# A change to a kernel

A Trainium2 kernel in raw Bass. Each change is traced through the code before it is run; then its result is given, and at the end why.

## The inputs

From the reference program:

~~~python
kernel_name = 'mk_macaron_d2_jaxref_r4_4fc705'
~~~

The reference program's inputs, by name, type and shape:

~~~text
L0_attn_x: float32 [4, 1024, 256]
L0_attn_Wqkv: float32 [768, 256]
L0_attn_bqkv: float32 [768]
L0_attn_Wpre: float32 [16, 16]
L0_attn_Wpost: float32 [16, 16]
L0_attn_Wout: float32 [256, 256]
L0_attn_bout: float32 [256]
L0_ffn_Wr: float32 [256, 8]
L0_ffn_br: float32 [8]
L0_ffn_W_up: float32 [4, 256, 682]
L0_ffn_b_up: float32 [4, 682]
L0_ffn_W_down: float32 [8, 682, 256]
L0_ffn_b_down: float32 [8, 256]
L1_attn_w_qkv: float32 [256, 768]
L1_attn_proj_matrix: float32 [16, 16, 64]
L1_attn_w_out: float32 [256, 256]
L1_attn_b_out: float32 [256]
L1_ffn_W_r: float32 [256, 256]
L1_ffn_W_k: float32 [256, 256]
L1_ffn_W_v: float32 [256, 256]
L1_ffn_mu_r: float32 [256]
L1_ffn_mu_k: float32 [256]
~~~

## The kernel

This version passes the check below. Parts that the changes do not touch are left out, as marked.

~~~python
import math
from contextlib import ExitStack, contextmanager
import concourse.bass as bass
from concourse import mybir
P = 128
ALU = mybir.AluOpType
ACT = mybir.ActivationFunctionType
F32 = mybir.dt.float32
BF16 = mybir.dt.bfloat16
I32 = mybir.dt.int32
AX_X = mybir.AxisListType.X
BATCH, SEQ, DIM = 4, 1024, 256
KC = DIM // P
TILES = BATCH * SEQ // P
# ... lines 15 to 20 left out
def chain(engine, sem):
    count = [0]
    def link(instruction):
        count[0] += 1
        instruction.then_inc(sem, 1)
        engine.wait_ge(sem, count[0])
    return link
# ... lines 28 to 30 left out
    def sem(n):
        taken.append(nc.alloc_semaphore(name=f"{name}_{n}"))
        return taken[-1]
# ... lines 34 to 36 left out
def layernorm_stats(nc, g, name, x_in=None, copies=()):
    with ExitStack() as ctx:
        sem = ctx.enter_context(stage_semaphores(nc, name))
        x_in_done = [sem(f"x_in{b}") for b in range(BATCH)]
# ... lines 41 to 45 left out
        block = ctx.enter_context(nc.Block())
        per = TILES // BATCH
        @block.sync
        def _(sp):
            if x_in is not None:
                for b in range(BATCH):
                    sp.dma_start(g.x[:, b * per:(b + 1) * per, :],
                                 x_in[b * SEQ:(b + 1) * SEQ, :].rearrange("(t p) d -> p t d", p=P)).then_inc(x_in_done[b], 16)
            for to, source in copies:
                sp.dma_start(to, source).then_inc(copied, 16)
            if copies:
                sp.wait_ge(copied, 16 * len(copies))
        @block.vector
        def _(dve):
            nc.vector.memset(g.minus_half[:, :], -0.5).then_inc(half_set, 1)
            for t in range(TILES):
                if x_in is not None and t % per == 0:
# ... lines 63 to 68 left out
            nc.vector.tensor_scalar(g.var_eps[:, :], g.aggr[:, :, 1], LN_EPS, None, ALU.add).then_inc(variance_ready, 1)
# ... lines 70 to 75 left out
def residual(nc, g, name):
    with ExitStack() as ctx:
        sb = lambda n, s, d=F32: ctx.enter_context(nc.sbuf_tensor(n, s, d))
# ... lines 79 to 85 left out
def store(nc, g, out):
    with ExitStack() as ctx:
        sem = ctx.enter_context(stage_semaphores(nc, "out"))
        stored = sem("x_stored")
        block = ctx.enter_context(nc.Block())
        @block.sync
        def _(sp):
            per = TILES // BATCH
            for b in range(BATCH):
                sp.dma_start(out[b * SEQ:(b + 1) * SEQ, :].rearrange("(t p) d -> p t d", p=P),
                             g.x[:, b * per:(b + 1) * per, :]).then_inc(stored, 16)
            sp.wait_ge(stored, 16 * BATCH)
def channel_mix(nc, g, name, w_r, w_k, w_v, mu_r, mu_k, x_in=None):
    layernorm_stats(nc, g, f"{name}_ln", x_in)
    with ExitStack() as ctx:
        sb = lambda n, s, d=F32: ctx.enter_context(nc.sbuf_tensor(f"{name}_{n}", s, d))
        ps = lambda n, s: ctx.enter_context(nc.psum_tensor(f"{name}_{n}", s, F32))
        sem = ctx.enter_context(stage_semaphores(nc, name))
# ... lines 104 to 114 left out
        psT = ps("psT", [P, KC, CHUNK])
        psR = ps("psR", [P, CT, DIM])
        psK = ps("psK", [P, KC, CHUNK])
        psV = ps("psV", [P, CT, DIM])
# ... lines 119 to 133 left out
        block = ctx.enter_context(nc.Block())
# ... lines 135 to 142 left out
        def _(sp):
            for n, wt in enumerate((w_r, w_k, w_v)):
                sp.dma_start(w[:, n], wt.rearrange("(c p) d -> p c d", p=P)).then_inc(weights_in, 16)
            for n, m in enumerate((mu_r, mu_k)):
                sp.dma_start(mu[:, n, :], m).then_inc(weights_in, 16)
        @block.vector
        def _(dve):
            def normalise(n):
                for t in range(CT):
                    tile = n * CT + t
                    last = nc.vector.tensor_scalar(
                        xn[:, t, :], g.x[:, bass.ds(tile, 1), :].rearrange("p a d -> p (a d)"),
                        g.aggr[:, bass.ds(tile, 1), 0], g.rstd[:, bass.ds(tile, 1)], ALU.subtract, ALU.mult)
                last.then_inc(xn_ready, 1)
            def mix(n, slot):
                dve.wait_ge(diff_ready, n + 1)
                for m, mixed in enumerate((xr, xk)):
                    for c in range(KC):
                        last = nc.vector.scalar_tensor_tensor(
                            mixed[:, slot, c, :], diff[:, c, :], mu[:, m, c:c + 1], xT[:, slot, c, 0:CHUNK], ALU.mult, ALU.add)
# ... lines 163 to 186 left out
        def _(pool):
# ... lines 188 to 191 left out
            def step(n, slot, left):
# ... lines 193 to 198 left out
                xs = g.x[:, bass.ds(n * CT, CT), :]
                nc.gpsimd.tensor_tensor(xs, xs, delta[:, slot], ALU.add).then_inc(added, 1)
# ... lines 201 to 256 left out
HD = DIM // HEADS
# ... lines 258 to 270 left out
def talking_heads(nc, g, x_dram, w_qkv, b_qkv, w_pre, w_post, w_post_all, w_out, b_out, cos, sin, same_token):
    with ExitStack() as ctx:
        sb = lambda n, s, d=F32: ctx.enter_context(nc.sbuf_tensor(f"at_{n}", s, d))
        ps = lambda n, s: ctx.enter_context(nc.psum_tensor(f"at_{n}", s, F32))
        sem = ctx.enter_context(stage_semaphores(nc, "at"))
# ... lines 276 to 323 left out
        psL = ps("logits", [P, 2, SEQ])
        psM = ps("mixed", [P, 2, 512])
        psO = ps("o", [P, OC, P])
        psT = ps("misc", [P, 512])
        const_in = sem("const_in")
        const_ready = sem("const_ready")
# ... lines 330 to 332 left out
        x_in = sem("x_in")
# ... lines 334 to 373 left out
        block = ctx.enter_context(nc.Block())
# ... lines 375 to 396 left out
        def _(sp):
            bc = lambda a: a.partition_broadcast(P)
            for dst, src in ((wqkv[:, :, :], w_qkv.rearrange("(c p) d -> p c d", p=P)),
# ... lines 400 to 406 left out
                sp.dma_start(dst, src).then_inc(const_in, 16)
            for b in range(BATCH):
                rows = x_dram[bass.ds(b * SEQ, SEQ), :].rearrange("(t p) d -> p t d", p=P)
                sp.dma_start(x[:, :, :], rows).then_inc(x_in, 16)
                sp.wait_ge(x_ready, (b + 1) * BT)
                sp.dma_start(rows, x[:, :, :]).then_inc(x_out, 16)
                sp.wait_ge(x_out, (b + 1) * 16)
        @block.vector
        def _(dve):
# ... lines 416 to 419 left out
            nc.vector.memset(minus_half[:, :], -0.5).then_inc(const_ready, 1)
            dve.wait_ge(const_in, 16 * CONSTS)
            nc.vector.tensor_scalar(wpre[:, :, :], wpre[:, :, :], SCALE, None, ALU.mult).then_inc(const_ready, 1)
            nc.vector.tensor_tensor(wpost[:, :, :], wpost16[:, :].unsqueeze(2).broadcast_to([P, HEADS, GI]),
                                    samet[:, :].rearrange("p (g i) -> p g i", i=GI), ALU.mult).then_inc(const_ready, 1)
            nc.vector.memset(ones[:, :], 1.0).then_inc(const_ready, 1)
            nc.vector.memset(vmax[:, 3:4], 0.5).then_inc(const_ready, 1)
            nc.vector.tensor_reduce(wmax[:, :], wabs[:, :], AX_X, ALU.max, apply_absolute_value=True).then_inc(const_ready, 1)
            nc.vector.tensor_tensor(wsquare[:, :, :], wqkv[:, :, 2 * DIM:], wqkv[:, :, 2 * DIM:], ALU.mult).then_inc(const_ready, 1)
            nc.vector.tensor_reduce(vmax[:, 1:2], bqkv[:, 2 * DIM:], AX_X, ALU.max, apply_absolute_value=True).then_inc(const_ready, 1)
            dve.wait_ge(const_ready, 8)
            nc.vector.tensor_scalar(unscale[:, :], wmax[:, :], HEADS / A_MAX, 1e-30, ALU.mult, ALU.max).then_inc(const_ready, 1)
            dve.wait_ge(const_ready, 9)
            nc.vector.reciprocal(rescale[:, :], unscale[:, :]).then_inc(const_ready, 1)
            dve.wait_ge(const_ready, 10)
            nc.vector.tensor_scalar(wpost[:, :, :], wpost[:, :, :], rescale[:, 0:1], P_SCALE, ALU.mult, ALU.mult).then_inc(const_ready, 1)
# ... lines 436 to 438 left out
            nc.vector.tensor_scalar(vmax[:, 2:3], vmax[:, 2:3], DIM ** 0.5, vmax[:, 1:2], ALU.mult, ALU.add).then_inc(norm_ready, 1)
# ... lines 440 to 448 left out
            def high_q(b, k, slot):
                src = qT[:, :, bass.ds(k * GI, GI)].unsqueeze(2).broadcast_to([P, KC, HEADS, GI])
                weights = wpre[:, :, :].unsqueeze(3).broadcast_to([P, KC, HEADS, GI])
                dve.wait_ge(logits_done, free(b * GROUPS + k))
                nc.vector.tensor_tensor(q_hi[:, slot].rearrange("p c (g i) -> p c g i", i=GI), src, weights, ALU.mult).then_inc(q_hi_done, 1)
            def row_max(n, slot):
# ... lines 455 to 457 left out
                nc.vector.tensor_scalar(nbias[:, slot:slot + 1], nmax[:, slot:slot + 1], math.log(P_SCALE), None, ALU.add).then_inc(bias_done, 1)
# ... lines 459 to 468 left out
            def step(b, t, k, slot, left, after_tile):
# ... lines 470 to 473 left out
                for half in range(2):
# ... lines 475 to 477 left out
                    nc.vector.scalar_tensor_tensor(
                        a_lo[:, blocks, :, bass.ds(k * GI, GI)].rearrange("p j g i -> p (j g) i"),
                        psM[:, half, :].rearrange("p (j i) -> p j i", i=GI), 1 / P_SCALE,
                        a_hi[:, blocks, :, bass.ds(k * GI, GI)].rearrange("p j g i -> p (j g) i"),
# ... lines 482 to 486 left out
            with dve.Fori(0, BATCH) as b:
                dve.wait_ge(x_in, (b + 1) * 16)
# ... lines 489 to 495 left out
                nc.vector.tensor_scalar(var_eps[:, :], aggr[:, :, 1], LN_EPS, None, ALU.add).then_inc(var_ready, 1)
# ... lines 497 to 506 left out
                for t in range(BT):
# ... lines 508 to 511 left out
                    nc.vector.tensor_tensor(qkv[:, :], psL[:, t % 2, 0:3 * DIM], bqkv[:, :], ALU.add).then_inc(qkv_ready, 1)
                    dve.wait_ge(qkv_ready, m + 1)
                    qk = qkv[:, 0:2 * DIM].rearrange("p (h a f) -> p h a f", a=2, f=HALF)
                    c1 = cost[:, t, :].unsqueeze(1).broadcast_to([P, 2 * HEADS, HALF])
                    s1 = sint[:, t, :].unsqueeze(1).broadcast_to([P, 2 * HEADS, HALF])
# ... lines 517 to 523 left out
                    nc.vector.tensor_tensor(rot[:, :, 1, :], rot[:, :, 1, :], rope_a[:, :, 1, :], ALU.add).then_inc(rot_ready, 1)
# ... lines 525 to 535 left out
                for t in range(BT):
                    m = b * BT + t
                    nc.vector.tensor_tensor(x[:, t, :], x[:, t, :], bout[:, :], ALU.add).then_inc(biased, 1)
                    dve.wait_ge(biased, m + 1)
                    dve.wait_ge(out_done, m + 1)
                    nc.vector.tensor_tensor(x[:, t, :], x[:, t, :], psL[:, t % 2, 0:DIM], ALU.add).then_inc(x_ready, 1)
        @block.gpsimd
        def _(pool):
# ... lines 544 to 546 left out
            pool.wait_ge(const_ready, 11)
            pool.wait_ge(norm_ready, 1)
            nc.gpsimd.tensor_tensor(vmax[:, 2:3], vmax[:, 0:1], vmax[:, 3:4], ALU.pow).then_inc(root_ready, 1)
            weights = wpre[:, :, :].unsqueeze(3).broadcast_to([P, KC, HEADS, GI])
            def build_q(b, k, slot):
                n = b * GROUPS + k
                src = qT[:, :, bass.ds(k * GI, GI)].unsqueeze(2).broadcast_to([P, KC, HEADS, GI])
# ... lines 554 to 582 left out
        def _(act):
# ... lines 584 to 597 left out
            def high_a(n, k, half):
                act.wait_ge(mixed_done, n * 2 + half + 1 + 2 * SLOTS)
                nc.scalar.mul(a_hi[:, half * 4:half * 4 + 4, :, bass.ds(k * GI, GI)],
                              psM[:, half, :].rearrange("p (j g i) -> p j g i", j=4, g=HEADS), 1 / P_SCALE).then_inc(a_hi_done, 1)
            def copy_o(b, t):
                act.wait_ge(o_done, b * BT + t + 1)
                nc.scalar.activation(oT[:, bass.ds(t, 1), :, :].rearrange("p a c i -> p (a c i)"),
# ... lines 605 to 637 left out
        def _(pe):
# ... lines 639 to 641 left out
            pe.wait_ge(const_ready, 8)
# ... lines 643 to 688 left out
            with pe.Fori(0, BATCH) as b:
# ... lines 690 to 700 left out
                for t in range(BT):
# ... lines 702 to 711 left out
                    for lo, hi in ((0, 512), (512, 768)):
                        for c in range(KC):
                            last = nc.tensor.matmul(psL[:, t % 2, lo:hi], xnT[:, t % 2, c, :], wqkv[:, c, lo:hi], start=c == 0, stop=c == KC - 1)
# ... lines 715 to 732 left out
FEAT = 64
# ... lines 734 to 738 left out
def linear_attention(nc, g, name, w_qkv, proj, w_out, b_out):
    layernorm_stats(nc, g, f"{name}_ln")
    with ExitStack() as ctx:
        sb = lambda n, s, d=F32: ctx.enter_context(nc.sbuf_tensor(f"{name}_{n}", s, d))
        ps = lambda n, s: ctx.enter_context(nc.psum_tensor(f"{name}_{n}", s, F32))
        sem = ctx.enter_context(stage_semaphores(nc, name))
# ... lines 745 to 766 left out
        psT = ps("psT", [P, KC, CHUNK])
        psQ = ps("psQ", [P, 2, CHUNK])
        psF = ps("psF", [P, FS, CHUNK])
        const_in = sem("const_in")
# ... lines 771 to 796 left out
        block = ctx.enter_context(nc.Block())
# ... lines 798 to 805 left out
        def _(sp):
            sp.dma_start(wqkv[:, :, :], w_qkv.rearrange("(c p) d -> p c d", p=P)).then_inc(const_in, 16)
            sp.dma_start(wout[:, :, :], w_out.rearrange("(c p) d -> p c d", p=P)).then_inc(const_in, 16)
            sp.dma_start(bout[:, :], b_out.partition_broadcast(P)).then_inc(const_in, 16)
            sp.wait_ge(diag_zero, 1)
            for h in range(HEADS):
                c, m = h // HPC, h % HPC
                sp.dma_start(proj_diag[m * HD:(m + 1) * HD, c, m * FEAT:(m + 1) * FEAT], proj[h]).then_inc(diag_in, 16)
        on_act = lambda u: u % 2 == 0
        @block.vector
        def _(dve):
# ... lines 817 to 822 left out
            def feature(b, u):
# ... lines 824 to 829 left out
                nc.vector.scalar_tensor_tensor(into, psF[:, u % FS, :], 0.0, exped[:, u % FS, :], ALU.max, ALU.add).then_inc(psF_free, 1)
# ... lines 831 to 841 left out
            def add_bias(b, t):
# ... lines 843 to 846 left out
                nc.vector.tensor_tensor(delta[:, t % 2], psQ[:, s, 0:DIM], bout[:, :], ALU.add).then_inc(delta_ready, 1)
# ... lines 848 to 854 left out
            dve.wait_ge(const_in, 16 * 3)
            with dve.Fori(0, BATCH) as b:
                for k in range(BT):
                    t = b * BT + k
                    last = nc.vector.tensor_scalar(
                        xn[:, k, :], g.x[:, bass.ds(t, 1), :].rearrange("p a d -> p (a d)"),
                        g.aggr[:, bass.ds(t, 1), 0], g.rstd[:, bass.ds(t, 1)], ALU.subtract, ALU.mult)
# ... lines 862 to 874 left out
        def _(pool):
            pool.sem_inc(delta_free, 2)
            with pool.Fori(0, BATCH) as b:
                for t in range(BT):
                    n = b * BT + t
                    pool.wait_ge(delta_ready, n + 1)
                    xs = g.x[:, bass.ds(n, 1), :].rearrange("p a d -> p (a d)")
                    nc.gpsimd.tensor_tensor(xs, xs, delta[:, t % 2], ALU.add).then_inc(delta_free, 1)
        @block.scalar
        def _(act):
# ... lines 885 to 894 left out
            with act.Fori(0, BATCH) as b:
# ... lines 896 to 928 left out
                for m in range(2):
                    rows, cols = slice(m * FEAT, (m + 1) * FEAT), slice(m * HD, (m + 1) * HD)
                    for k in range(2):
                        lo = (2 * k + m) * V1
                        source = psT[rows, :, 0:4 * QUAD * V1].rearrange("p a (j v) -> p a j v", v=QUAD * V1)[:, :, k::2, :]
                        pick = lambda a: a[rows, :, cols].rearrange("p (a j) v -> p a j v", a=2)[:, :, k::2, :]
                        nc.scalar.copy(pick(kv), source[:, :, :, lo:lo + HD]).then_inc(kv_ready, 1)
                        nc.scalar.copy(pick(k_sum), source[:, :, :, lo + HD:lo + V1].broadcast_to([FEAT, 2, 2, HD])).then_inc(kv_ready, 1)
# ... lines 937 to 943 left out
        def _(pe):
# ... lines 945 to 956 left out
            pe.wait_ge(const_in, 16 * 3)
# ... lines 958 to 974 left out
                        else:
                            for m in range(2):
                                t = (k - 2 * KC) * 2 + m
                                for c in range(KC):
                                    last = nc.tensor.matmul(psQ[:, u % 2, m * DIM:(m + 1) * DIM], xT[:, c, t * P:(t + 1) * P], wqkv[:, c, 2 * DIM:3 * DIM], start=c == 0, stop=c == KC - 1)
                        last.then_inc(proj_done, 1)
                pe.wait_ge(qkv_ready, b * QKV_UNITS + QKV_UNITS)
                for u in range(UNITS):
                    pe.wait_ge(psF_free, b * F_USES + (u + 1))
                    if u < K_UNITS:
                        t, c = divmod(u, KC)
                        nc.tensor.matmul(psF[:, u % FS, :], kT[:, c, t * P:(t + 1) * P], proj_diag[:, c, :], start=True, stop=True).then_inc(feat_done, 1)
                    else:
                        h, pair = divmod(u - K_UNITS, PAIRS)
                        c, m = divmod(pair, PAIRS // KC)
                        nc.tensor.matmul(psF[:, u % FS, :], proj_diag[:, c, m * P:(m + 1) * P], qT[:, c, h * CHUNK:(h + 1) * CHUNK], start=True, stop=True).then_inc(feat_done, 1)
                    if u >= K_UNITS + 4 and (u - K_UNITS) % 3 == 0:
                        sums(b, (u - K_UNITS) // 3 - 2)
                pe.wait_ge(kvT_ready, b * 2 + 2)
                pe.wait_ge(psT_free, b * T_USES + T_USES)
                for pair in range(PAIRS):
                    group, k = divmod(pair, 2)
                    lo = (pair % 4) * QUAD * V1
                    last = nc.tensor.transpose(psT[:, pair // 4, lo:lo + QUAD * V1], kvT[0:QUAD * V1, group, k * P:(k + 1) * P], g.ident[0:QUAD * V1, 0:QUAD * V1])
                last.then_inc(kv_transposed, 1)
                pe.wait_ge(kv_ready, b * 8 + 8)
                for o in range(O_UNITS):
                    h, c = divmod(o, KC)
                    pe.wait_ge(psF_free, b * F_USES + (UNITS + 2 * o + 2 if o else UNITS + FS))
                    for part, left in ((1, k_sum), (0, kv)):
                        for q in range(4):
                            last = nc.tensor.matmul(psF[q * 32:(q + 1) * 32, (UNITS + 2 * o + part) % FS, :], left[:, c * 4 + q, :],
                                                    q_feat[:, c * 4 + q, h * CHUNK:(h + 1) * CHUNK], start=True, stop=True, skip_group_check=True)
                        last.then_inc(attended, 1)
                for t in range(BT):
                    u = QKV_UNITS + 2 + t
                    if t % CT == 0:
                        pe.wait_ge(oT_ready, b * O_UNITS + (t // CT + 1) * KC)
                    pe.wait_ge(slot_free[u % 2], b * SLOT_USES + (u // 2 + 1))
                    for c in range(KC):
                        last = nc.tensor.matmul(psQ[:, u % 2, 0:DIM], oT[:, c, t * P:(t + 1) * P], wout[:, c, :], start=c == 0, stop=c == KC - 1)
                    last.then_inc(out_done, 1)
EXPERTS = 8
PER_GROUP = 2
FFN = int(DIM * 4 * (2.0 / 3.0))
FB = (FFN + P - 1) // P
FLAST = FFN - (FB - 1) * P
CAPACITY = TILES * P // EXPERTS
# ... lines 1023 to 1029 stand in the diff
        ps = lambda n, s: ctx.enter_context(nc.psum_tensor(f"{name}_{n}", s, F32))
        sem = ctx.enter_context(stage_semaphores(nc, name))
# ... lines 1032 to 1038 stand in the diff
        segment = sb("segment", [P, 2 * ET])
        tokp = sb("tokp", [P, 1])
        tokt = sb("tokt", [P, EXPERTS, TILES])
        xT = sb("xT", [P, 2, 4, KC, P])
        logit = sb("logit", [P, TILES, EXPERTS])
        top = sb("top", [P, TILES])
        prob = sb("prob", [P, EXPERTS, TILES])
        ge = sb("ge", [P, EXPERTS, TILES])
        count = sb("count", [P, EXPERTS], BF16)
        thr = sb("thr", [P, EXPERTS])
        base = sb("base", [P, EXPERTS])
        cand = sb("cand", [P, EXPERTS])
        kept = sb("kept", [P, EXPERTS])
        mask = sb("mask", [P, 2, EXPERTS, TILES], BF16)
        total = sb("total", [P, 2, EXPERTS, TILES])
        running = sb("running", [P, 2, EXPERTS, TILES])
# ... lines 1055 to 1069 stand in the diff
        transposed = sem("transposed")
        xT_ready = sem("xT_ready")
        routed = sem("routed")
        shifted = sem("shifted")
        exp_ready = sem("exp_ready")
        step_done = sem("dve_step")
        counted = sem("counted")
        summed = sem("summed")
# ... lines 1078 to 1086 stand in the diff
        EXP_STEPS = [64, 32, 16, 8, 4, 2, 1]
        MANTISSA = 23
# ... lines 1089 to 1095 stand in the diff
            sp.wait_ge(rows_ready, 1)
            sp.dma_start(rows_dram.rearrange("(t p) r -> p t r", p=P), g.rows[:, :, :]).then_inc(rows_out, 16)
# ... lines 1098 to 1107 stand in the diff
                    last = nc.vector.tensor_scalar(
                        g.rows[:, bass.ds(t, 1), 0:DIM].rearrange("p a d -> p (a d)"),
                        g.x[:, bass.ds(t, 1), :].rearrange("p a d -> p (a d)"),
                        g.aggr[:, bass.ds(t, 1), 0], g.rstd[:, bass.ds(t, 1)], ALU.subtract, ALU.mult)
                last.then_inc(xn_ready, 1)
            link = chain(dve, step_done)
            dve.wait_ge(routed, TILES // 4)
            link(nc.vector.tensor_tensor(logit[:, :, :], psR[:, :, :], br[:, :].unsqueeze(1).broadcast_to([P, TILES, EXPERTS]), ALU.add))
            link(nc.vector.tensor_reduce(top[:, :], logit[:, :, :], AX_X, ALU.max))
            nc.vector.tensor_tensor(logit[:, :, :], logit[:, :, :], top[:, :].unsqueeze(2).broadcast_to([P, TILES, EXPERTS]), ALU.subtract).then_inc(shifted, 1)
            dve.wait_ge(exp_ready, 1)
            link(nc.vector.tensor_reduce(top[:, :], logit[:, :, :], AX_X, ALU.add))
            link(nc.vector.reciprocal(top[:, :], top[:, :]))
            link(nc.vector.tensor_tensor(prob[:, :, :].rearrange("p e t -> p t e"), logit[:, :, :], top[:, :].unsqueeze(2).broadcast_to([P, TILES, EXPERTS]), ALU.mult))
            nc.vector.tensor_copy(g.rows[:, :, DIM:ROW], prob[:, :, :].rearrange("p e t -> p t e")).then_inc(rows_ready, 1)
            link(nc.vector.memset(thr[:, :], 2.0 ** -126))
            link(nc.vector.tensor_scalar(cand[:, :], thr[:, :], 2.0 ** EXP_STEPS[0], None, ALU.mult))
            def at_or_above():
                link(nc.vector.tensor_tensor(ge[:, :, :], prob[:, :, :], cand[:, :].unsqueeze(2).broadcast_to([P, EXPERTS, TILES]), ALU.is_ge))
                nc.vector.tensor_reduce(count[:, :], ge[:, :, :], AX_X, ALU.add).then_inc(counted, 1)
            def keep():
                link(nc.vector.scalar_tensor_tensor(kept[:, :], psC[:, 0:EXPERTS], float(CAPACITY), cand[:, :], ALU.is_ge, ALU.mult))
                link(nc.vector.tensor_tensor(thr[:, :], thr[:, :], kept[:, :], ALU.max))
            with nc.allow_low_precision(reason="counts of at most 32 are exact in bfloat16"):
                for k, e in enumerate(EXP_STEPS):
                    at_or_above()
                    dve.wait_ge(summed, k + 1)
                    keep()
                    if k + 1 < len(EXP_STEPS):
                        link(nc.vector.tensor_scalar(cand[:, :], thr[:, :], 2.0 ** EXP_STEPS[k + 1], None, ALU.mult))
                link(nc.vector.tensor_scalar(base[:, :], thr[:, :], 0.5, None, ALU.mult))
                for k in range(MANTISSA):
                    link(nc.vector.scalar_tensor_tensor(cand[:, :], base[:, :], 2.0 ** -k, thr[:, :], ALU.mult, ALU.add))
                    at_or_above()
                    dve.wait_ge(summed, len(EXP_STEPS) + k + 1)
                    keep()
                link(nc.vector.tensor_copy(cand[:, :], thr[:, :]))
                at_or_above()
                dve.wait_ge(summed, len(EXP_STEPS) + MANTISSA + 1)
                link(nc.vector.scalar_tensor_tensor(thr[:, :], psC[:, 0:EXPERTS], float(CAPACITY), cand[:, :], ALU.is_ge, ALU.mult))
            wide = thr[:, :].unsqueeze(2).broadcast_to([P, EXPERTS, TILES])
            nc.vector.tensor_tensor(mask[:, 0], prob[:, :, :], wide, ALU.is_gt).then_inc(masks_ready, 1)
            nc.vector.tensor_tensor(mask[:, 1], prob[:, :, :], wide, ALU.is_equal).then_inc(masks_ready, 1)
            dve.wait_ge(masks_ready, 2)
            flat = lambda a: a.rearrange("p m e t -> p (m e t)")
            dve.wait_ge(prefix_done, 1)
            link(nc.vector.tensor_copy(flat(total[:, :, :, :]), psC[:, :]))
            dve.sem_inc(total_ready, 1)
            link(nc.vector.tensor_tensor_scan(flat(running[:, :, :, :]), segment[:, :], flat(total[:, :, :, :]), 0.0, ALU.mult, ALU.add))
            link(nc.vector.tensor_tensor(flat(before[:, :, :, :]), flat(running[:, :, :, :]), flat(total[:, :, :, :]), ALU.subtract))
            dve.wait_ge(prefix_done, 2)
            link(nc.vector.tensor_tensor(flat(before[:, :, :, :]), flat(before[:, :, :, :]), psC[:, :], ALU.add))
            link(nc.vector.tensor_tensor(before[:, 1], before[:, 1], running[:, 0, :, TILES - 1:TILES].broadcast_to([P, EXPERTS, TILES]), ALU.add))
            link(nc.vector.tensor_tensor(before[:, :, :, :], before[:, :, :, :], mask[:, :, :, :], ALU.mult))
            link(nc.vector.tensor_tensor(pos[:, :, :], before[:, 0], before[:, 1], ALU.add))
            link(nc.vector.tensor_tensor(hi[:, :, :], mask[:, 0], mask[:, 1], ALU.add))
            link(nc.vector.tensor_scalar(hi[:, :, :], hi[:, :, :], -BLOCKED, BLOCKED, ALU.mult, ALU.add))
            link(nc.vector.tensor_tensor(pos[:, :, :], pos[:, :, :], hi[:, :, :], ALU.add))
            link(nc.vector.tensor_scalar(hi[:, :, :], pos[:, :, :], float(P), None, ALU.is_ge))
            for k in range(2, EC):
# ... lines 1168 to 1185 stand in the diff
                for slot in range(2):
                    act.wait_ge(transposed, i * 2 + slot + 1)
                    nc.scalar.copy(xT[:, slot], psT[:, slot]).then_inc(xT_ready, 1)
            act.wait_ge(shifted, 1)
            nc.scalar.activation(logit[:, :, :], logit[:, :, :], ACT.Exp).then_inc(exp_ready, 1)
        @block.tensor
        def _(pe):
            def transposes(n, slot):
                pe.wait_ge(xn_ready, n + 1)
                for k in range(4):
# ... lines 1196 to 1202 stand in the diff
                if n + 1 < TILES // 4:
                    if n >= 1:
                        pe.wait_ge(xT_ready, n)
                    transposes(n + 1, 1 - slot)
                pe.wait_ge(xT_ready, n + 1)
                for k in range(4):
                    for c in range(KC):
                        last = nc.tensor.matmul(psR[:, n * 4 + k, :], xT[:, slot, k, c, :], wr[:, c, :], start=c == 0, stop=c == KC - 1)
                last.then_inc(routed, 1)
            for k in range(len(EXP_STEPS) + MANTISSA + 1):
                pe.wait_ge(counted, k + 1)
                nc.tensor.matmul(psC[:, 0:EXPERTS], ones_bf[:, :], count[:, :], start=True, stop=True).then_inc(summed, 1)
            pe.wait_ge(masks_ready, 2)
            flat = mask[:, :, :, :].rearrange("p m e t -> p (m e t)")
# ... lines 1217 to 1230 stand in the diff
        sem = ctx.enter_context(stage_semaphores(nc, name))
        rows = sb("rows", [P, EXPERTS * EC, ROW])
        rowsT = sb("rowsT", [P, KC, CAPACITY])
        wup = sb("wup", [P, KC, FFN])
        bup = sb("bup", [P, FB, EXPERTS // PER_GROUP])
        wdown = sb("wdown", [P, PER_GROUP, FB, DIM])
# ... lines 1237 to 1248 stand in the diff
        rowsT_ready = sem("rowsT_ready")
        up_done = sem("up_done")
        hidden_ready = sem("hidden_ready")
        down_done = sem("down_done")
# ... lines 1253 to 1265 stand in the diff
            for gr in range(GROUPS_):
                if gr:
                    sp.wait_ge(up_done, gr * PER_GROUP * FB)
                sp.dma_start(wup[:, :, :], w_up[gr].rearrange("(c p) f -> p c f", p=P)).then_inc(up_in, 16)
                for m in range(PER_GROUP):
                    e = gr * PER_GROUP + m
                    if gr:
                        sp.wait_ge(down_done, e - PER_GROUP + 1)
                    sp.dma_start(wdown[:, m, 0:FB - 1, :], w_down[e, 0:full, :].rearrange("(f p) d -> p f d", p=P)).then_inc(down_in[m], 16)
                    sp.dma_start(wdown[0:FLAST, m, FB - 1, :], w_down[e, full:FFN, :]).then_inc(down_in[m], 16)
# ... lines 1276 to 1285 stand in the diff
                    pool.wait_ge(added, e * EC * 16)
# ... lines 1287 to 1297 stand in the diff
                dve.wait_ge(down_done, e + 1)
                if e >= 2:
                    dve.wait_ge(added, (e - 1) * EC * 16)
                nc.vector.tensor_tensor(y[:, slot], psD[:, :, :], bdown[:, e, :].unsqueeze(1).broadcast_to([P, EC, DIM]), ALU.add).then_inc(y_bias, 1)
                dve.wait_ge(y_bias, e + 1)
                for k in range(EC):
                    c = e * EC + k
                    last = nc.vector.tensor_scalar(y[:, slot, k, :], y[:, slot, k, :], rows[:, c, DIM + e:DIM + e + 1], 0.5, ALU.mult, ALU.mult)
                last.then_inc(y_ready, 1)
        @block.scalar
        def _(act):
            act.wait_ge(const_in, 48)
            for e in range(EXPERTS):
                act.wait_ge(transposed, e + 1)
                nc.scalar.copy(rowsT[:, :, :], psT[:, :, :]).then_inc(rowsT_ready, 1)
                for f in range(FB):
                    n = e * FB + f
                    act.wait_ge(up_done, n + 1)
                    if e >= 2 and f == 0:
                        act.wait_ge(down_done, e - 1)
                    nc.scalar.activation(hidden[0:size(f), e % 2, f, :], psU[0:size(f), n % 2, :], ACT.Silu,
# ... lines 1319 to 1324 stand in the diff
                    pe.wait_ge(rowsT_ready, e)
                for k in range(EC):
                    for c in range(KC):
                        last = nc.tensor.transpose(psT[:, c, k * P:(k + 1) * P], rows[:, e * EC + k, c * P:(c + 1) * P], g.ident[:, :])
                last.then_inc(transposed, 1)
            def up(e):
                pe.wait_ge(up_in, (e // PER_GROUP + 1) * 16)
                pe.wait_ge(rowsT_ready, e + 1)
                for f in range(FB):
                    n = e * FB + f
                    if n >= 2:
                        pe.wait_ge(hidden_ready, n - 1)
                    for c in range(KC):
                        last = nc.tensor.matmul(psU[0:size(f), n % 2, :], wup[:, c, f * P:f * P + size(f)], rowsT[:, c, :], start=c == 0, stop=c == KC - 1)
                    last.then_inc(up_done, 1)
            def down(e):
                pe.wait_ge(down_in[e % PER_GROUP], (e // PER_GROUP + 1) * 32)
                pe.wait_ge(hidden_ready, (e + 1) * FB)
                if e:
                    pe.wait_ge(y_ready, e)
                for k in range(EC):
                    for f in range(FB):
# ... lines 1347 to 1365 stand in the diff
        g = Common()
        g.ident = ctx.enter_context(nc.sbuf_tensor("ident", [P, P], F32))
        x_dram = nc.dram_tensor("x_scratch", [TILES * P, DIM], F32).ap()
        rows_dram = nc.dram_tensor("rows_scratch", [TILES * P, ROW], F32).ap()
        start = ((g.ident[:, :], a["ident"]), (x_dram, a["x"]))
        if "moe1" in stages:
            moe(nc, g, "moe1", a, x_dram, a["x"], rows_dram, start)
        else:
            with residual(nc, g, "start"):
                layernorm_stats(nc, g, "start", a["x"], start)
        if "attn" in stages:
            talking_heads(nc, g, x_dram, a["Wqkv"], a["bqkv"], a["Wpre"], a["Wpost"], a["Wpost_all"], a["Wout"], a["bout"], a["cos"], a["sin"], a["same_token"])
        if "moe2" in stages:
            moe(nc, g, "moe2", a, x_dram, x_dram, rows_dram)
        with residual(nc, g, "last"):
            if "mix1" in stages:
                channel_mix(nc, g, "mix1", a["W_r"], a["W_k"], a["W_v"], a["mu_r"], a["mu_k"], x_dram)
            else:
                layernorm_stats(nc, g, "last", x_dram)
            if "lin" in stages:
                linear_attention(nc, g, "lin", a["w_qkv"], a["proj_matrix"], a["w_out"], a["b_out"])
            if "mix2" in stages:
                channel_mix(nc, g, "mix2", a["W_r"], a["W_k"], a["W_v"], a["mu_r"], a["mu_k"])
            store(nc, g, out)
def kernel(**inputs):
    import numpy as _np
    import concourse.bacc as _bacc
    from concourse import mybir as _mybir
    from concourse.bass_utils import run_bass_kernel_spmd as _run
    f32 = _np.float32
    w = {name: _np.asarray(value) for name, value in inputs.items()}
    inv = (1.0 / f32(10000.0) ** (_np.arange(0, HD, 2, dtype=f32) / f32(HD))).astype(f32)
    angle = (_np.arange(SEQ, dtype=f32)[:, None] * inv[None, :]).astype(f32).astype(_np.float64)
    arrays = {
        "x": w["L0_attn_x"].reshape(BATCH * SEQ, DIM),
        "Wqkv": w["L0_attn_Wqkv"].T,
        "bqkv": w["L0_attn_bqkv"],
        "Wpre": _np.repeat(w["L0_attn_Wpre"].T, HD, axis=0),
        "Wpost": _np.repeat(w["L0_attn_Wpost"].T, GI, axis=0),
        "Wpost_all": w["L0_attn_Wpost"].reshape(-1),
        "Wout": _np.repeat(w["L0_attn_Wout"].T.reshape(OC, HEADS // OC, 1, HD, DIM), 2, axis=2).reshape(OC, P, DIM).transpose(1, 0, 2),
        "bout": w["L0_attn_bout"],
        "cos": _np.cos(angle).astype(f32),
        "sin": _np.sin(angle).astype(f32),
        "same_token": _np.tile(_np.eye(GI, dtype=f32), (HEADS, HEADS)),
        "ident": _np.eye(P, dtype=f32),
        "Wr": w["L0_ffn_Wr"],
        "br": w["L0_ffn_br"],
        "W_up": w["L0_ffn_W_up"],
        "b_up": w["L0_ffn_b_up"].T,
        "W_down": w["L0_ffn_W_down"],
        "b_down": w["L0_ffn_b_down"].reshape(-1),
        "iota": _np.arange(P, dtype=f32),
        "tri": _np.triu(_np.ones((P, P), f32), 1),
        "seg": _np.tile((_np.arange(TILES) > 0).astype(f32), 2 * EXPERTS),
        "tok_p": _np.arange(P, dtype=f32)[:, None],
        "tok_t": _np.tile(_np.arange(TILES, dtype=f32), EXPERTS),
# ... lines 1423 to 1442 left out
~~~

## The check

Each version is built for the chip and then run in the instruction-level simulator with its race detector on. The run must end, and the outputs must be finite and agree with the reference within bounds. A version can fail by a data race, a semaphore race, a deadlock, NaN or inf, wrong values, a read of memory that it has not written, or a refusal by the build. The simulator fills memory that was never written with NaN and refuses most reads of bytes that still belong to an earlier tile.

## Change 1, to the kernel above

~~~diff
--- before.py
+++ after.py
@@ -1023,7 +1023,7 @@
 EC = CAPACITY // P
 ROW = DIM + EXPERTS
 BLOCKED = 4096.0
-def route(nc, g, name, w_r, b_r, rows_dram, iota128, tri, seg, tok_p, tok_t, x_in=None, copies=()):
+def route(nc, g, name, w_r, b_r, rows_dram, tri, seg, tok_p, tok_t, x_in=None, copies=()):
     layernorm_stats(nc, g, f"{name}_ln", x_in, copies)
     with ExitStack() as ctx:
         sb = lambda n, s, d=F32: ctx.enter_context(nc.sbuf_tensor(f"{name}_{n}", s, d))
@@ -1032,7 +1032,6 @@
         ET = EXPERTS * TILES
         wr = sb("wr", [P, KC, EXPERTS])
         br = sb("br", [P, EXPERTS])
-        iota_row = sb("iota_row", [P, P])
         tri_sb = sb("tri", [P, P])
         tri_bf = sb("tri_bf", [P, P], BF16)
         ones_bf = sb("ones_bf", [P, P], BF16)
@@ -1055,15 +1054,10 @@
         before = sb("before", [P, 2, EXPERTS, TILES])
         pos = sb("pos", [P, EXPERTS, TILES])
         hi = sb("hi", [P, EXPERTS, TILES])
-        low = sb("low", [P, EXPERTS, TILES])
-        low_bf = sb("low_bf", [P, EXPERTS, TILES], BF16)
-        iota_bf = sb("iota_bf", [P, P], BF16)
-        values = sb("values", [P, EXPERTS, TILES, EC, 2], BF16)
-        onehot = sb("onehot", [P, 2, TILES, P], BF16)
+        low, values = g.place, g.values
         psT = ps("psT", [P, 2, 4, KC, P])
         psR = ps("psR", [P, TILES, EXPERTS])
         psC = ps("psC", [P, 512])
-        psI = ps("psI", [P, EXPERTS, EC, 2])
         const_in = sem("const_in")
         const_ready = sem("const_ready")
         xn_ready = sem("xn_ready")
@@ -1078,9 +1072,6 @@
         masks_ready = sem("masks_ready")
         prefix_done = sem("prefix_done")
         total_ready = sem("total_ready")
-        values_ready = sem("values_ready")
-        onehot_ready = sem("onehot_ready")
-        listed = sem("listed")
         rows_ready = sem("rows_ready")
         rows_out = sem("rows_out")
         block = ctx.enter_context(nc.Block())
@@ -1089,7 +1080,7 @@
         @block.sync
         def _(sp):
             for dst, src in ((wr[:, :, :], w_r.rearrange("(c p) e -> p c e", p=P)), (br[:, :], b_r.partition_broadcast(P)),
-                             (iota_row[:, :], iota128.partition_broadcast(P)), (tri_sb[:, :], tri),
+                             (tri_sb[:, :], tri),
                              (segment[:, :], seg.partition_broadcast(P)), (tokp[:, :], tok_p),
                              (tokt[:, :, :].rearrange("p e t -> p (e t)"), tok_t.partition_broadcast(P))):
                 sp.dma_start(dst, src).then_inc(const_in, 16)
@@ -1098,10 +1089,9 @@
             sp.wait_ge(rows_out, 16)
         @block.vector
         def _(dve):
-            dve.wait_ge(const_in, 16 * 7)
+            dve.wait_ge(const_in, 16 * 6)
             nc.vector.tensor_copy(tri_bf[:, :], tri_sb[:, :]).then_inc(const_ready, 1)
             nc.vector.memset(ones_bf[:, :], 1.0).then_inc(const_ready, 1)
-            nc.vector.tensor_copy(iota_bf[:, :], iota_row[:, :]).then_inc(const_ready, 1)
             with dve.Fori(0, TILES // 4) as i:
                 for k in range(4):
                     t = i * 4 + k
@@ -1168,18 +1158,8 @@
                 link(nc.vector.scalar_tensor_tensor(hi[:, :, :], pos[:, :, :], float(k * P), hi[:, :, :], ALU.is_ge, ALU.add))
             link(nc.vector.scalar_tensor_tensor(low[:, :, :], hi[:, :, :], -float(P), pos[:, :, :], ALU.mult, ALU.add))
             for k in range(EC):
-                nc.vector.tensor_scalar(values[:, :, :, k, 0], hi[:, :, :], float(k), tokp[:, 0:1], ALU.is_equal, ALU.mult).then_inc(values_ready, 1)
-                nc.vector.scalar_tensor_tensor(values[:, :, :, k, 1], hi[:, :, :], float(k), tokt[:, :, :], ALU.is_equal, ALU.mult).then_inc(values_ready, 1)
-            link(nc.vector.tensor_scalar(low_bf[:, :, :], low[:, :, :], 2.0 * P, None, ALU.min))
-            for e in range(EXPERTS):
-                if e >= 2:
-                    dve.wait_ge(listed, e - 1)
-                nc.vector.tensor_tensor(onehot[:, e % 2], low_bf[:, e, :].unsqueeze(2).broadcast_to([P, TILES, P]),
-                                        iota_bf[:, :].unsqueeze(1).broadcast_to([P, TILES, P]), ALU.is_equal).then_inc(onehot_ready, 1)
-            dve.wait_ge(listed, EXPERTS)
-            link(nc.vector.tensor_copy(before[:, 0, :, 0:EC * 2].rearrange("p e (k v) -> p e k v", v=2), psI[:, :, :, :]))
-            got = before[:, 0, :, 0:EC * 2].rearrange("p e (k v) -> p e k v", v=2)
-            link(nc.vector.scalar_tensor_tensor(g.index[:, :].rearrange("p (e k) -> p e k", k=EC), got[:, :, :, 1], float(P), got[:, :, :, 0], ALU.mult, ALU.add))
+                nc.vector.tensor_scalar(values[:, :, :, k, 0], hi[:, :, :], float(k), tokp[:, 0:1], ALU.is_equal, ALU.mult)
+                nc.vector.scalar_tensor_tensor(values[:, :, :, k, 1], hi[:, :, :], float(k), tokt[:, :, :], ALU.is_equal, ALU.mult)
         @block.scalar
         def _(act):
             with act.Fori(0, TILES // 8) as i:
@@ -1196,7 +1176,7 @@
                     for c in range(KC):
                         last = nc.tensor.transpose(psT[:, slot, k, c, :], g.rows[:, n * 4 + k, c * P:(c + 1) * P], g.ident[:, :])
                 last.then_inc(transposed, 1)
-            pe.wait_ge(const_ready, 3)
+            pe.wait_ge(const_ready, 2)
             transposes(0, 0)
             for n in range(TILES // 4):
                 slot = n % 2
@@ -1217,14 +1197,7 @@
             nc.tensor.matmul(psC[:, :], ones_bf[:, :], flat, start=True, stop=True).then_inc(prefix_done, 1)
             pe.wait_ge(total_ready, 1)
             nc.tensor.matmul(psC[:, :], tri_bf[:, :], flat, start=True, stop=True).then_inc(prefix_done, 1)
-            pe.wait_ge(values_ready, 2 * EC)
-            for e in range(EXPERTS):
-                pe.wait_ge(onehot_ready, e + 1)
-                for t in range(TILES):
-                    last = nc.tensor.matmul(psI[:, e].rearrange("p k v -> p (k v)"), onehot[:, e % 2, t, :],
-                                            values[:, e, t].rearrange("p k v -> p (k v)"), start=t == 0, stop=t == TILES - 1)
-                last.then_inc(listed, 1)
-def experts(nc, g, name, x_dram, rows_dram, w_up, b_up, w_down, b_down):
+def experts(nc, g, name, x_dram, rows_dram, w_up, b_up, w_down, b_down, iota128):
     with ExitStack() as ctx:
         sb = lambda n, s, d=F32: ctx.enter_context(nc.sbuf_tensor(f"{name}_{n}", s, d))
         ps = lambda n, s: ctx.enter_context(nc.psum_tensor(f"{name}_{n}", s, F32))
@@ -1237,12 +1210,21 @@
         bdown = sb("bdown", [P, EXPERTS, DIM])
         hidden = sb("hidden", [P, 2, FB, CAPACITY])
         y = sb("y", [P, 2, EC, DIM])
+        iota_row = sb("iota_row", [P, P])
+        onehot = sb("onehot", [P, 2, TILES, P], BF16)
+        number = sb("number", [P, EXPERTS, EC, 2])
+        index = sb("index", [P, EXPERTS, EC], I32)
+        psI = ps("psI", [P, EXPERTS, EC, 2])
         psT = ps("psT", [P, KC, CAPACITY])
         psU = ps("psU", [P, 2, CAPACITY])
         psD = ps("psD", [P, EC, DIM])
         const_in = sem("const_in")
         gathered = [sem(f"gathered{e}") for e in range(EXPERTS)]
-        gathered_all = sem("gathered_all")
+        iota_in = sem("iota_in")
+        onehot_ready = sem("onehot_ready")
+        listed = sem("listed")
+        number_ready = sem("number_ready")
+        index_ready = sem("index_ready")
         up_in = sem("up_in")
         down_in = [sem(f"down_in{m}") for m in range(PER_GROUP)]
         transposed = sem("transposed")
@@ -1253,13 +1235,13 @@
         y_bias = sem("y_bias")
         y_ready = sem("y_ready")
         added = sem("added")
-        credits = sem("credits")
         block = ctx.enter_context(nc.Block())
         GROUPS_ = EXPERTS // PER_GROUP
         size = lambda f: P if f < FB - 1 else FLAST
         @block.sync
         def _(sp):
             full = (FB - 1) * P
+            sp.dma_start(iota_row[:, :], iota128.partition_broadcast(P)).then_inc(iota_in, 16)
             sp.dma_start(bup[:, 0:FB - 1, :], b_up[0:full, :].rearrange("(f p) g -> p f g", p=P)).then_inc(const_in, 16)
             sp.dma_start(bup[0:FLAST, FB - 1, :], b_up[full:FFN, :]).then_inc(const_in, 16)
             sp.dma_start(bdown[:, :, :].rearrange("p e d -> p (e d)"), b_down.partition_broadcast(P)).then_inc(const_in, 16)
@@ -1276,10 +1258,11 @@
         @block.gpsimd
         def _(pool):
             for e in range(EXPERTS):
+                pool.wait_ge(index_ready, e + 1)
                 for k in range(EC):
                     c = e * EC + k
                     nc.gpsimd.indirect_dma_start(
-                        rows[:, c, :], None, rows_dram, bass.IndirectOffsetOnAxis(ap=g.index[:, c:c + 1], axis=0)).then_inc(gathered[e], 16)
+                        rows[:, c, :], None, rows_dram, bass.IndirectOffsetOnAxis(ap=index[:, e, k:k + 1], axis=0)).then_inc(gathered[e], 16)
             for e in range(EXPERTS):
                 pool.wait_ge(y_ready, e + 1)
                 if e:
@@ -1287,11 +1270,24 @@
                 for k in range(EC):
                     c = e * EC + k
                     nc.gpsimd.indirect_dma_start(
-                        x_dram, bass.IndirectOffsetOnAxis(ap=g.index[:, c:c + 1], axis=0), y[:, e % 2, k, :], None,
+                        x_dram, bass.IndirectOffsetOnAxis(ap=index[:, e, k:k + 1], axis=0), y[:, e % 2, k, :], None,
                         compute_op=ALU.add).then_inc(added, 16)
             pool.wait_ge(added, EXPERTS * EC * 16)
         @block.vector
         def _(dve):
+            dve.wait_ge(iota_in, 16)
+            for e in range(EXPERTS + 1):
+                if e < EXPERTS:
+                    if e >= 2:
+                        dve.wait_ge(listed, e - 1)
+                    nc.vector.tensor_tensor(onehot[:, e % 2], g.place[:, e, :].unsqueeze(2).broadcast_to([P, TILES, P]),
+                                            iota_row[:, :].unsqueeze(1).broadcast_to([P, TILES, P]), ALU.is_equal).then_inc(onehot_ready, 1)
+                if e >= 1:
+                    dve.wait_ge(listed, e)
+                    nc.vector.tensor_copy(number[:, e - 1], psI[:, e - 1]).then_inc(number_ready, 1)
+                    dve.wait_ge(number_ready, e)
+                    nc.vector.scalar_tensor_tensor(index[:, e - 1, :], number[:, e - 1, :, 1], float(P), number[:, e - 1, :, 0],
+                                                   ALU.mult, ALU.add).then_inc(index_ready, 1)
             dve.wait_ge(const_in, 48)
             for e in range(EXPERTS):
                 slot = e % 2
@@ -1319,6 +1315,12 @@
                                          bias=bup[0:size(f), f, e // PER_GROUP:e // PER_GROUP + 1]).then_inc(hidden_ready, 1)
         @block.tensor
         def _(pe):
+            def make_list(e):
+                pe.wait_ge(onehot_ready, e + 1)
+                for t in range(TILES):
+                    last = nc.tensor.matmul(psI[:, e].rearrange("p k v -> p (k v)"), onehot[:, e % 2, t, :],
+                                            g.values[:, e, t].rearrange("p k v -> p (k v)"), start=t == 0, stop=t == TILES - 1)
+                last.then_inc(listed, 1)
             def take(e):
                 pe.wait_ge(gathered[e], EC * 16)
                 if e:
@@ -1347,19 +1349,25 @@
                         last = nc.tensor.matmul(psD[:, k, :], hidden[0:size(f), e % 2, f, k * P:(k + 1) * P], wdown[0:size(f), e % PER_GROUP, f, :],
                                                 start=f == 0, stop=f == FB - 1)
                 last.then_inc(down_done, 1)
+            make_list(0)
+            make_list(1)
             take(0)
+            make_list(2)
             up(0)
             for e in range(EXPERTS):
+                if e + 3 < EXPERTS:
+                    make_list(e + 3)
                 if e + 1 < EXPERTS:
                     take(e + 1)
                     up(e + 1)
                 down(e)
 def moe(nc, g, name, a, x_dram, x_from, rows_dram, copies=()):
     with ExitStack() as ctx:
-        g.index = ctx.enter_context(nc.sbuf_tensor(f"{name}_index", [P, EXPERTS * EC], I32))
+        g.place = ctx.enter_context(nc.sbuf_tensor(f"{name}_place", [P, EXPERTS, TILES], F32))
+        g.values = ctx.enter_context(nc.sbuf_tensor(f"{name}_values", [P, EXPERTS, TILES, EC, 2], BF16))
         with residual(nc, g, name), nc.sbuf_tensor(f"{name}_gather_rows", [P, TILES, ROW], F32) as g.rows:
-            route(nc, g, f"{name}_r", a["Wr"], a["br"], rows_dram, a["iota"], a["tri"], a["seg"], a["tok_p"], a["tok_t"], x_from, copies)
-        experts(nc, g, f"{name}_x", x_dram, rows_dram, a["W_up"], a["b_up"], a["W_down"], a["b_down"])
+            route(nc, g, f"{name}_r", a["Wr"], a["br"], rows_dram, a["tri"], a["seg"], a["tok_p"], a["tok_t"], x_from, copies)
+        experts(nc, g, f"{name}_x", x_dram, rows_dram, a["W_up"], a["b_up"], a["W_down"], a["b_down"], a["iota"])
 ALL_STAGES = ("moe1", "attn", "moe2", "mix1", "lin", "mix2")
 def program(nc, a, out, stages=ALL_STAGES):
     with ExitStack() as ctx:
~~~

### Trace

1. The diff, in order.
 - `route`: drops `iota_row`, `low_bf`, `iota_bf`, local `values`, `onehot`, `psI`, and semaphores `values_ready`, `onehot_ready`, `listed`. `low, values` become `g.place, g.values`. `const_in` goes from 7 to 6 DMAs, `const_ready` from 3 to 2. The list making on VectorE and TensorE is removed.
 - `experts`: gains `iota_row`, `onehot` (2 slots), `number`, `index`, `psI` and five semaphores. It loses `gathered_all` and `credits`.
 - Sync queue: one new DMA on `iota_in`.
 - Pool: waits `index_ready` per expert, and offsets come from `index[:, e, k:k + 1]`.
 - VectorE: a new loop of `EXPERTS + 1` trips before `dve.wait_ge(const_in, 48)`.
 - TensorE: `make_list(e)`, placed at 0, 1, then 2, then `e + 3` inside the main loop.
 - `moe`: allocates `g.place` and `g.values`, and passes `a["iota"]` to `experts`.

2. Counts in `route`. The printed DMA tuple now holds wr, br, tri, segment, tokp, tokt: six, and the wait is `16 * 6`. `const_ready` gets one increment from the `tri_bf` copy and one from the `ones_bf` memset: two, and TensorE waits for 2. Both agree.

3. Is the lost clamp `2.0 * P` needed? CAPACITY is 32·128/8 = 512 and EC = 4, so `hi` reaches at most 3. A blocked position is at least 4096, so its `low` is at least 4096 − 384 = 3712, which matches no iota value 0..127. The clamp came with the bf16 copy. Now `g.place` and `iota_row` are both fp32 and the comparison is exact. No wrong row arises here.

4. Who writes `g.place` and `g.values` before `experts` reads them? `low` is written through `link(nc.vector.scalar_tensor_tensor(low...`. The `values` writes for k = 0..3 and both columns fill all EC×2 entries. They now carry no increment. They are the last VectorE work of `route`'s Block, and the readers are in another Block. The contexts `g.place` and `g.values` in `moe` outlive `residual` and `g.rows`, so the bytes stay theirs. What the Block exit emits is not printed, but this hand-over has the same form as `g.index`, which crossed by Block exit after its `link`; the missing increment leaves a small residual doubt only.

5. Space. `onehot` is 2·32·128·2 = 16384 bytes per partition, `iota_row` 512, `values` 4096, `place` 1024. The named `experts` buffers come to roughly 97 KB, far from the limit. PSUM: `psT`, `psU`, `psD` take 4096 bytes each, six banks, and `psI` is 256 bytes. In `route`, `psC` (512 fp32) follows the 1024-byte `psR` and is written whole by one matmul, which needs bank alignment, so a small tensor ahead of large ones is already placed safely there. Seven banks fit in eight.

6. Operands. The onehot comparison reads two SBUF inputs, both starting at partition 0. `number` is copied out of PSUM by VectorE, and `index` is I32 in SBUF from SBUF inputs. The matmul has bf16 `onehot` and bf16 `g.values`. All are legal. `number[:, e-1]` is guarded by `dve.wait_ge(number_ready, e)`.

7. Does VectorE read the `psI` bank while TensorE writes it? On trip e = 1 VectorE issues onehot 1 (`onehot_ready` = 2), waits `listed` ≥ 1, and copies `psI[:, 0]`. TensorE, after `make_list(0)`, runs `make_list(1)` on `onehot_ready` ≥ 2 alone and writes `psI[:, 1]`. Both are in one 256-byte tensor, in one bank and the same quadrants. No wait orders the copy against these matmuls. The Trainium skill says two engines on one bank and quadrant collide even at disjoint columns. This is a possible conflict, depending on the overlap and on how the checker treats disjoint columns. Byte overlap there is none.

8. Onehot slots: onehot e overwrites slot e % 2 after `listed` ≥ e − 1, meaning lists 0..e−2 are done. For e = 2 that is list 0, the last user of slot 0. This closes.

9. Can the queues run to the end? First trips: VectorE trips 0 and 1 give onehots 0 and 1; TensorE lists 0 and 1; VectorE gives `index_ready` 1; Pool gathers expert 0; `take(0)` passes. VectorE trip 2 passes its `listed` waits, and onehot 2 feeds `make_list(2)`. Then `up(0)`.

10. TensorE main loop. At e = 0: `make_list(3)`, `take(1)`, `up(1)`, `down(0)`. `take(1)` needs `index_ready` 2, available since list 1 is made. `down(0)` has no `y_ready` wait because of `if e:`. At e = 1: `make_list(4)` (needs onehot 4, hence `listed` 3, reached), `take(2)`, `up(2)`, then `down(1)`, whose lines read `if e: pe.wait_ge(y_ready, e)`. So it needs `y_ready` ≥ 1. At this point `listed` = 5.

11. Who raises `y_ready`? Only `last.then_inc(y_ready, 1)` in the VectorE expert loop, which stands after `dve.wait_ge(const_in, 48)`, after the new list loop. That loop must finish all nine trips. Trip 5: onehot 5 needs `listed` ≥ 4, then `listed` ≥ 5; both hold. Trip 6: onehot 6 needs `listed` ≥ 5, which holds, then `dve.wait_ge(listed, 6)`. The sixth increment comes from `make_list(5)`, issued by TensorE at e = 2, after `down(1)`.

12. Does anything break this? TensorE's queue stands at `y_ready` ≥ 1 ahead of `make_list(5)`, and VectorE stands at `listed` ≥ 6 ahead of the first `y_ready`. No other line raises either semaphore. The Trainium skill lets TensorE pull only weight loads ahead of matmuls, never past a sequencer wait of this kind, and VectorE is strict FIFO. Two waits face each other on every schedule.

13. Pool is a bystander: it has `index_ready` 5 and waits for 6. Sync waits on `down_done` or `up_done` for later weights. Neither can free the pair.

14. Weighing. The circular wait is certain: TensorE at `down(1)`, VectorE at trip 6. The bank sharing of step 7 comes earlier in time, but depends on how overlapping disjoint columns are judged. The forecast is that the run stops with VectorE waiting on `listed` 6 and TensorE on `y_ready` 1, with the bank conflict as the chief alternative.

Verdict before the run: it deadlocks (chance of passing: 2 in 100).

### Result

The version failed with a data race.

~~~text
PsumBankConflict: PSUM bank conflict (core 0): PE WRITE(moe1_x_psI) and the earlier DVE READ(moe1_x_psI) both use PSUM bank 0, partitions 0-31, and nothing orders them: the earlier instruction is DVE instruction #290 and engine PE is only synchronized with DVE instructions through #289.
Prior Instruction I-1185 : DVE TensorCopy wait:S[moe1_x_listed]>=1 out=[dt.float32@moe1_x_number_set:[[64, 128], [1, 8]]] in=[dt.float32@moe1_x_psI_set:[[64, 128], [1, 8]]]  update:S[moe1_x_number_ready]++1
Current Instruction I-1448 :  PE Matmult wait:S[moe1_x_onehot_ready]>=2 out=[dt.float32@moe1_x_psI_set+8:[[64, 128], [1, 8]]] in=[dt.bfloat16@moe1_values_set+256:[[2048, 128], [1, 8]], dt.bfloat16@moe1_x_onehot_set+4096:[[8192, 128], [1, 128]]] start_tensor_calc=True stop_tensor_calc=False tile_size=(128, 128) tile_position=(0, 0) 
~~~

## Trying a fix

Step 7: PE's `psI[:, 1]` Matmult waits only `onehot_ready` ≥ 2, while DVE #290 copies `psI[:, 0]`; PE is synchronized through #289. `make_list` must wait `number_ready` ≥ e. Step 12's hidden circular wait also needs every list before `down(1)`; Pool scatters only after all gathers, so TensorE's order is changed.

~~~diff
--- before.py
+++ after.py
@@ -1318,4 +1318,6 @@
             def make_list(e):
                 pe.wait_ge(onehot_ready, e + 1)
+                if e:
+                    pe.wait_ge(number_ready, e)
                 for t in range(TILES):
                     last = nc.tensor.matmul(psI[:, e].rearrange("p k v -> p (k v)"), onehot[:, e % 2, t, :],
@@ -1356,6 +1358,6 @@
             up(0)
             for e in range(EXPERTS):
-                if e + 3 < EXPERTS:
-                    make_list(e + 3)
+                for n in range(3 * e + 3, min(3 * e + 6, EXPERTS)):
+                    make_list(n)
                 if e + 1 < EXPERTS:
                     take(e + 1)
~~~

VectorE trip e raises `number_ready` to e after needing only `listed` ≥ e, so list e and copy e - 1 alternate without a cycle. Lists 3, 4, 5 and then 6, 7 precede `down(1)`, so all nine trips end before `y_ready` is needed. Pool's eight gathers can then finish too. No buffer is added. The remaining risk is a fault beyond the first message, such as the placement of `psI` beside other PSUM tensors or the values. Chance of passing: 88 in 100.

The patched version passed the check.

The run confirms that the patched version passes the whole check; it was not run on a chip. The bank wait cures the reported conflict by ordering each copy before the next list. The loop hunk answers the circular wait, which no run showed, and neither hunk was run alone. Given up are the overlap of copy e − 1 with list e and the spreading of lists 4 to 7 over later iterations of TensorE's main loop.

## Why change 1 failed

The deciding rule is in the message and in the Trainium skill's PSUM page: TensorE writing while VectorE reads one bank and quadrant collides even at disjoint columns, giving error 1004 and mostly wrong reads. A chip would be exposed whenever the accesses meet in time.

Before the change, `dve.wait_ge(listed, EXPERTS)` stood ahead of a single copy of the whole `psI`, so no list was being written while VectorE read the bank.

The trace in hindsight. Step 14 went wrong. It ranked the deadlock first because the circular wait "is certain", and made the conflict depend on "how overlapping disjoint columns are judged". Step 7 had already found the pair and the missing wait, and had cited the rule that disjoint columns still collide; that rule answers the question left open. With no wait between copy 0 and list 1, the conflict is met before TensorE reaches `down(1)`.

The deadlock of steps 9 to 13 recounts correctly from the code, but no run showed it: the failing version stopped earlier, and the patched version issues `make_list(5)` before `down(0)` and the last lists before `down(1)`.

The 97 KB of step 5 counts only the buffers that `experts` had before; with `iota_row`, `onehot`, `number` and `index` they take 113,968 bytes per partition, which still fits.

To carry over. When per-item results share a PSUM bank and quadrant and one engine can drain item e while TensorE fills item e + 1, check that a wait orders the two accesses, even with disjoint columns. Rank such an unordered pair ahead of a deadlock the program reaches later.
